# A change to a kernel

A Trainium2 kernel in raw Bass. Each change is traced through the code before it is run; then its result is given, and at the end why.

## The inputs

The reference program's inputs, by name, type and shape:

~~~text
x: float32 [12500, 16]
src: int32 [400000]
dst: int32 [400000]
edge_attr_8: float32 [400000, 8]
L1_gnn_node_enc_w0: float32 [16, 64]
L1_gnn_node_enc_b0: float32 [64]
L1_gnn_node_enc_w1: float32 [64, 64]
L1_gnn_node_enc_b1: float32 [64]
L1_gnn_node_enc_g: float32 [64]
L1_gnn_node_enc_beta: float32 [64]
L1_gnn_edge_enc_w0: float32 [8, 64]
L1_gnn_edge_enc_b0: float32 [64]
L1_gnn_edge_enc_w1: float32 [64, 64]
L1_gnn_edge_enc_b1: float32 [64]
L1_gnn_edge_enc_g: float32 [64]
L1_gnn_edge_enc_beta: float32 [64]
L1_gnn_edge_blk_w0: float32 [2, 192, 64]
L1_gnn_edge_blk_b0: float32 [2, 64]
L1_gnn_edge_blk_w1: float32 [2, 64, 64]
L1_gnn_edge_blk_b1: float32 [2, 64]
L1_gnn_edge_blk_g: float32 [2, 64]
L1_gnn_edge_blk_beta: float32 [2, 64]
L1_gnn_node_blk_w0: float32 [2, 128, 64]
L1_gnn_node_blk_b0: float32 [2, 64]
L1_gnn_node_blk_w1: float32 [2, 64, 64]
L1_gnn_node_blk_b1: float32 [2, 64]
L1_gnn_node_blk_g: float32 [2, 64]
L1_gnn_node_blk_beta: float32 [2, 64]
L1_gnn_dec_w0: float32 [64, 64]
L1_gnn_dec_b0: float32 [64]
L1_gnn_dec_w1: float32 [64, 16]
L1_gnn_dec_b1: float32 [16]
~~~

## The kernel

This version passes the check below. Parts that the changes do not touch are left out, as marked.

~~~python
from contextlib import ExitStack, contextmanager
import concourse.bass as bass
from concourse import mybir
ALU = mybir.AluOpType
ACT = mybir.ActivationFunctionType
AX_X = mybir.AxisListType.X
F32 = mybir.dt.float32
BF16 = mybir.dt.bfloat16
I32 = mybir.dt.int32
U32 = mybir.dt.uint32
P = 128
N_NODES, N_EDGES, X_DIM, E_DIM, D, OUT_DIM, STEPS = 12500, 400000, 16, 8, 64, 16, 2
TILES = 4
CHUNK = TILES * P
ROUND = 2 * CHUNK
# ... lines 16 to 19 left out
NODES = 2 * NT * NODE_TILE
HI = NODES // P
N_TABLE = P * -(-(N_NODES + 1) // P)
# ... lines 23 to 28 left out
ONE_AT = X_DIM
DEG_ROW = XROW + X_DIM
LAST_BASE = WIN * (-(-N_NODES // WIN))
BLOCK_E = P * P
QUAD = 4
FAST_ROUNDS = QUAD * -(-N_EDGES // (QUAD * ROUND))
FAST_BLOCKS = -(-FAST_ROUNDS * ROUND // BLOCK_E)
WINDOWS = -(-N_NODES // WIN)
SLOT_CHUNKS = -(-N_EDGES // CHUNK) + WINDOWS
MAX_BLOCKS = -(-SLOT_CHUNKS * CHUNK // BLOCK_E)
SLOTS = MAX_BLOCKS * BLOCK_E
MAX_ROUNDS = SLOTS // ROUND
# ... lines 41 to 46 left out
LIST_BLOCKS = 3
EARLY = LIST_BLOCKS * BLOCK_E // ROUND
AHEAD = 50
NHI = N_TABLE // P
# ... lines 51 to 79 left out
def wait(eng, sem, slot, per=1):
# ... lines 81 to 87 left out
def every_round(pool, body, count_sb, first=0):
# ... lines 89 to 94 left out
def gather_sender_x(pool, n, gr, idx_all, table, g_in):
    if n >= QUAD:
        pool.wait_ge(g_in[n % QUAD], n // QUAD * 128)
    for j in range(8):
        pool.indirect_dma_start(
            out=gr[:, n % RING, j, :], out_offset=None, in_=table,
            in_offset=bass.IndirectOffsetOnAxis(ap=idx_all[:, 8 * n + j:8 * n + j + 1].bitcast(U32), axis=0),
        ).then_inc(g_in[n % QUAD], 16)
def rounds_and_nodes(eng, body, count_sb, first=1):
# ... lines 104 to 127 left out
def gnn_kernel(nc, x, src, dst, edge_attr, w, out):
    with ExitStack() as ctx:
        def sb(name, shape, dt=F32):
            return ctx.enter_context(nc.sbuf_tensor(name, shape, dt))
        def dram(name, shape, dt=F32):
            return nc.dram_tensor(name, shape, dt, kind="Internal").ap()
        src_d = dram("src_slots", (SLOTS,), I32)
        dst_d = dram("dst_slots", (SLOTS,), I32)
        attr_d = dram("attr_slots", (SLOTS, E_DIM))
        base_d = dram("window_base", (2 * MAX_ROUNDS,), I32)
        local_d = dram("local_dst", (SLOTS,), BF16)
        digit_d = dram("src_digits", (2, EARLY, ROUND), BF16)
        xh_d = dram("normed_x", (N_TABLE, X_DIM))
        xg_d = dram("sender_x", (N_TABLE, X_DIM))
# ... lines 142 to 144 left out
        x2_d = dram("node_x", (NT, P, 2 * TILES * X_DIM))
        edge_d = dram("edge_state", (MAX_ROUNDS, P, CHUNK))
        part_f = sb("part_f", [P, 1])
        part64 = sb("part64", [P, 1])
        row_f = sb("row_f", [P, P])
        row_bf = sb("row_bf", [P, P], BF16)
        ident = sb("ident", [P, P])
# ... lines 152 to 169 left out
        agg = sb("agg", [P, NODES])
        buf = dict(
            part=sb("n_part", [XROW + XG, 2, NODE_TILE]), was=sb("n_was", [P, NODE_TILE]), h=sb("n_h", [P, NODE_TILE]),
            sq=sb("n_sq", [P, 8, D]), t=sb("n_t", [P, TILES, 2, D]), new=sb("n_new", [P, NODE_TILE]), hd=sb("n_hd", [P, NODE_TILE]),
            stage=[sb(f"n_stage{q}", [P, TILES, 2, D]) for q in range(2)], xin=sb("n_xin", [P, 2, TILES, X_DIM]),
            x2=sb("n_x2", [P, 2, TILES, X_DIM]), xh=sb("n_xh", [P, 2, TILES, X_DIM]), xs=sb("n_xs", [P, 2, TILES, X_DIM]),
            hn=sb("n_hn", [P, TILES, 2, X_DIM]), ht=sb("n_ht", [32, NODE_TILE]), res=sb("n_res", [P, 2, TILES, OUT_DIM]),
            **{k: sb("n_" + k, [P, 8]) for k in ("din", "mean", "var", "dev", "red", "sd", "rs")})
        base_sb = sb("base_sb", [1, 2 * MAX_ROUNDS], I32)
        count_sb = sb("count_sb", [1, 5], I32)
        deg = sb("deg", [P, P])
        aw_raw = [sb(f"aw_raw{s}", [D, D]) for s in range(STEPS)]
        late = ctx.enter_context(semaphores(nc, "late_"))
# ... lines 183 to 190 left out
        def load_weights(pool):
# ... lines 192 to 212 left out
            load(dec_b1[:, :], w["dec_b1"].rearrange("(a d) -> a d", a=1).broadcast_to([P, OUT_DIM]))
# ... lines 214 to 227 left out
        with ExitStack() as c1:
# ... lines 229 to 232 left out
            n_full = N_EDGES // CHUNK // P
            n_more = N_EDGES // CHUNK - n_full * P
            n_rest = N_EDGES % CHUNK
            xp = c1.enter_context(nc.sbuf_tensor("xp", [P, P, X_DIM], F32))
            hx = c1.enter_context(nc.sbuf_tensor("hx", [P, P, X_DIM], F32))
            chunk_i = c1.enter_context(nc.sbuf_tensor("chunk_i", [P, n_full + 1, CHUNK], I32))
            chunk_f = c1.enter_context(nc.sbuf_tensor("chunk_f", [P, n_full + 1, CHUNK], F32))
            rest_i = c1.enter_context(nc.sbuf_tensor("rest_i", [1, n_rest], I32))
# ... lines 241 to 246 left out
            need_i = c1.enter_context(nc.sbuf_tensor("need_i", [P, n_full + 2], I32))
            need = c1.enter_context(nc.sbuf_tensor("need", [P, n_full + 2], F32))
            no_node = c1.enter_context(nc.sbuf_tensor("no_node", [P, D], F32))
            sqx = c1.enter_context(nc.sbuf_tensor("sqx", [P, P, X_DIM], F32))
            red = c1.enter_context(nc.sbuf_tensor("red_x", [P, P], F32))
            rinv = c1.enter_context(nc.sbuf_tensor("rinv_x", [P, P], F32))
            far_ps = c1.enter_context(nc.psum_tensor("far_ps", [P, 512], F32))
            iota_i = c1.enter_context(nc.sbuf_tensor("iota_i", [P, P], I32))
            iota_p = c1.enter_context(nc.sbuf_tensor("iota_p", [P, 1], I32))
            tmp = c1.enter_context(nc.sbuf_tensor("tmp", [P, P], F32))
            hi_p = c1.enter_context(nc.sbuf_tensor("hi_p", [P, 1], F32))
            pad_s = c1.enter_context(nc.sbuf_tensor("pad_s", [P, 1024], I32))
            pad_t = c1.enter_context(nc.sbuf_tensor("pad_t", [P, 1024], I32))
# ... lines 260 to 262 left out
            with nc.Block() as block:
                @block.sync
                def _(sp):
                    sp.dma_start(chunk_i[:, 0:n_full, :], dst[0:n_full * P * CHUNK].rearrange(
                        "(k p e) -> p k e", p=P, e=CHUNK)).then_inc(s_dst, 16)
                    sp.wait_ge(s_pad, 1)
                    sp.dma_start(chunk_i[0:n_more, n_full, :], dst[n_full * P * CHUNK:N_EDGES - n_rest].rearrange(
                        "(p e) -> p e", e=CHUNK)).then_inc(s_dst, 16)
# ... lines 271 to 280 left out
                    sp.dma_start(xh_d.rearrange("(p q) c -> p q c", q=P), hx[0:NHI, :, :]).then_inc(s_zeros, 16)
                    sp.wait_ge(s_zeros, 80)
                @block.scalar
                def _(act):
                    q = N_EDGES // P
                    act.dma_start(src_d[0:N_EDGES].rearrange("(p q) -> p q", p=P),
                                  src.rearrange("(p q) -> p q", p=P)).then_inc(s_cp, 16)
                    act.dma_start(dst_d[0:N_EDGES].rearrange("(p q) -> p q", p=P),
# ... lines 289 to 291 left out
                    act.dma_start(src_d[N_EDGES:].rearrange("(p q) -> p q", p=P), pad_s[:, 0:q]).then_inc(s_cp, 16)
                    act.dma_start(dst_d[N_EDGES:].rearrange("(p q) -> p q", p=P), pad_t[:, 0:q]).then_inc(s_cp, 16)
# ... lines 294 to 296 left out
                    act.dma_start(base_d.rearrange("(a c) -> a c", a=1), dst_d.rearrange("(c e) -> e c", e=CHUNK)[0:1, :],
                                  allow_slow_non_contiguous=True).then_inc(s_cp, 16)
                    act.wait_ge(s_var, 1)
                    nc.scalar.activation(rinv[:, :], red[:, :], ACT.Sqrt, bias=eps_c[:, 0:1], scale=1.0 / X_DIM).then_inc(s_dev, 1)
# ... lines 301 to 320 left out
                def _(dve):
# ... lines 322 to 330 left out
                    step(v.tensor_copy(row_f[:, :], iota_i[:, :]))
                    step(v.tensor_copy(row_bf[:, :], iota_i[:, :]))
                    step(v.tensor_copy(part_f[:, :], iota_p[:, :]))
                    step(v.tensor_scalar(ident[:, :], row_f[:, :], part_f[:, 0:1], None, ALU.is_equal))
                    step(v.tensor_scalar(hi_p[:, :], part_f[:, :], 64.0, None, ALU.is_ge))
                    step(v.scalar_tensor_tensor(part64[:, :], hi_p[:, :], -64.0, part_f[:, :], ALU.mult, ALU.add))
                    step(v.tensor_scalar(tmp[:, :], row_f[:, :], 64.0, None, ALU.is_ge))
                    step(v.tensor_scalar(mean_w[:, :], tmp[:, :], hi_p[:, 0:1], 1.0 / D, ALU.is_equal, ALU.mult))
# ... lines 339 to 348 left out
                    step(v.memset(need[0:1, n_full + 1:], float(READY_STEP * (N_EDGES // CHUNK) - READY_LESS)))
# ... lines 350 to 356 left out
                    step(v.scalar_tensor_tensor(high[:, :], low[:, :], float(WIN), high[:, :], ALU.mult, ALU.max))
                    step(v.tensor_tensor(need[:, :], need[:, :], first_f[:, :], ALU.subtract))
                    step(v.scalar_tensor_tensor(high[:, :], need[:, :], float(WIN), high[:, :], ALU.mult, ALU.max))
# ... lines 360 to 365 left out
                    for i, (fast, most) in enumerate(((FAST_ROUNDS // QUAD, MAX_ROUNDS // QUAD), (FAST_BLOCKS, MAX_BLOCKS), (0, NT - 1))):
                        step(v.tensor_scalar(count_f[:, i + 1:i + 2], count_f[:, 0:1], float(most - fast), None, ALU.mult))
                    step(v.tensor_scalar(count_f[:, 4:5], count_f[:, 3:4], -1.0, float(NT - 1), ALU.mult, ALU.add))
                    step(v.tensor_copy(count_sb[:, :], count_f[:, :]))
                @block.tensor
                def _(pe):
                    pe.wait_ge(s_far, 1)
                    nc.tensor.matmul(far_ps[0:1, 0:P], far[:, 0:1], ident[:, :], start=True, stop=True).then_inc(s_far_row, 1)
        sort_by_window(nc, src, dst, edge_attr, src_d, dst_d, attr_d, base_d, count_sb, row_f, part_f, ident, s_at)
        idx_all = sb("idx_all", [P, MAX_ROUNDS * 8], I32)
# ... lines 376 to 382 stand in the diff
        parts_of = lambda mlp: b1_parts[:, VEC.index(mlp), :, :].rearrange("p j d -> p (j d)")
        nodes = dict(nc=nc, buf=buf, agg=agg, vecs=vecs, ident=ident, eps_c=eps_c, one_bf=one_bf)
        first_layer(nc, idx_all, loc_all, gr, g_in, take_ok, attr_d, xg_d, edge_d, base_sb, agg, enc_w0, w1["edge_enc"], parts_of("edge_enc"), one_bf, sum_g, ident,
                    row_f, vecs, eps_c, count_sb, raw, s_at, dict(
                        nodes, mlp="node_enc", w_in=nenc_w0, w_mid=w1["node_enc"], b1=parts_of("node_enc"), x=x, x2_d=x2_d,
                        new_d=node_d[0], proj=proj_w[0], tables=(ps_d[0], pr_d[0])))
        ring.close()
        for s in range(STEPS):
# ... lines 391 to 396 left out
            edge_step(nc, idx_all, loc_all, local_d, edge_d, ps_d[s], pr_d[s], base_sb, agg, ew0[s], w1[f"edge_blk{s}"],
                      parts_of(f"edge_blk{s}"), one_bf, ident, row_f, part64, vecs, eps_c, f"edge_blk{s}", s < STEPS - 1, count_sb, work)
def sort_by_window(nc, src, dst, edge_attr, src_d, dst_d, attr_d, base_d, count_sb, row_f, part_f, ident, s_at):
    with ExitStack() as ctx:
        def sb(name, shape, dt=F32):
            return ctx.enter_context(nc.sbuf_tensor("so_" + name, shape, dt))
        def ps(name):
            return ctx.enter_context(nc.psum_tensor("so_ps_" + name, [P, 512], F32))
        sem = ctx.enter_context(semaphores(nc, "so_"))
        W = 2 * P
        N_TILES = N_EDGES // P
        FILL = 8
        src_all, dst_all = sb("src_all", [P, N_TILES], I32), sb("dst_all", [P, N_TILES], I32)
        win_f = sb("win_f", [P, N_TILES])
        row_i, row_w = sb("row_i", [P, 2 * MAX_ROUNDS], I32), sb("row_w", [P, 2 * MAX_ROUNDS])
        ones = sb("ones", [P, P])
        before = sb("before", [P, P])
        fill_s, fill_t = (sb(k, [P, SLOTS // P // FILL], I32) for k in ("fill_s", "fill_t"))
        fill_a = sb("fill_a", [P, E_DIM * SLOTS // P // FILL])
        onehot, picked = sb("onehot", [P, W]), sb("picked", [P, W])
        size_i, size_f = sb("size_i", [P, 2], I32), sb("size_f", [P, 2])
# ... lines 418 to 420 left out
        base = sb("base", [1, 2 * MAX_ROUNDS], I32)
        base_f = sb("base_f", [1, 2 * MAX_ROUNDS])
        pos_f, pos = sb("pos_f", [P, 1]), sb("pos", [P, 1], I32)
        s_val, d_val, a_val = sb("s_val", [P, 1], I32), sb("d_val", [P, 1], I32), sb("a_val", [P, E_DIM])
# ... lines 425 to 432 left out
        with nc.Block() as block:
            @block.sync
            def _(sp):
                sort = sp.value_load(count_sb[0:1, 0:1], min_val=0, max_val=1)
                with sp.If(sort > 0):
# ... lines 438 to 441 left out
                    for table, fill in ((src_d, fill_s), (dst_d, fill_t)):
# ... lines 443 to 448 left out
                    sp.dma_start(base_d.rearrange("(a c) -> a c", a=1), base[:, :]).then_inc(base_out, 16)
# ... lines 450 to 463 left out
            def _(pool):
                sort = pool.value_load(count_sb[0:1, 0:1], min_val=0, max_val=1)
                with pool.If(sort > 0):
# ... lines 467 to 472 left out
                    def body(t):
# ... lines 474 to 476 left out
                        for table, value, arrived in ((src_d.rearrange("(e a) -> e a", a=1), s_val, put[0]),
                                                      (dst_d.rearrange("(e a) -> e a", a=1), d_val, put[1]),
# ... lines 479 to 486 left out
            def _(pe):
                sort = pe.value_load(count_sb[0:1, 0:1], min_val=0, max_val=1)
                with pe.If(sort > 0):
# ... lines 490 to 504 left out
                    for q in range(2):
                        nc.tensor.matmul(rank_ps[0:1, P * q:P * q + P], start[:, q:q + 1], ident[:, :], start=True, stop=True)
# ... lines 507 to 521 left out
            def _(dve):
                v = nc.vector
                sort = dve.value_load(count_sb[0:1, 0:1], min_val=0, max_val=1)
                with dve.If(sort > 0):
# ... lines 526 to 533 left out
                    step(v.tensor_scalar(before[:, :], row_f[:, :], part_f[:, 0:1], None, ALU.is_gt))
                    step(v.tensor_scalar(win_f[:, :].bitcast(I32), dst_all[:, :], 6, None, ALU.logical_shift_right))
                    step(v.tensor_copy(win_f[:, :], win_f[:, :].bitcast(I32)))
                    def bins(t):
                        v.tensor_scalar(onehot[:, :], row_w[:, 0:W], win_f[:, bass.ds(t, 1)], None,
                                        ALU.is_equal).then_inc(onehot_ok, 1)
# ... lines 540 to 545 left out
                    step(v.tensor_scalar(size_i[:, :], size_i[:, :], CHUNK - 1, None, ALU.add))
                    step(v.tensor_scalar(size_i[:, :], size_i[:, :], CHUNK.bit_length() - 1, None, ALU.logical_shift_right))
# ... lines 548 to 554 left out
                    step(v.tensor_scalar(cursor[:, :], rank_ps[0:1, 0:W], float(CHUNK), None, ALU.mult))
                    for half in range(2):
                        step(v.tensor_scalar(base_f[:, MAX_ROUNDS * half:MAX_ROUNDS * half + MAX_ROUNDS],
                                             base_ps[half][0:1, 0:MAX_ROUNDS], float(WIN), float(-WIN), ALU.mult, ALU.add))
                    v.tensor_scalar(base[:, :], base_f[:, :], float(LAST_BASE), None, ALU.min).then_inc(based, 1)
                    def place(t, first):
# ... lines 561 to 567 left out
                        v.tensor_copy(d_val[:, :], dst_all[:, bins_at])
                        bins(t)
                        dve.wait_ge(ranked, t + 1)
                        v.tensor_tensor(picked[:, :], onehot[:, :], rank_ps[:, 0:W], ALU.mult).then_inc(pos_step, 1)
                        dve.wait_ge(pos_step, t * 2 + 1)
                        v.tensor_reduce(pos_f[:, :], picked[:, :], AX_X, ALU.add).then_inc(pos_step, 1)
                        dve.wait_ge(pos_step, t * 2 + 2)
                        v.tensor_copy(pos[:, :], pos_f[:, :]).then_inc(pos_ok, 1)
                        v.tensor_tensor(cursor[:, :], cursor[:, :], more_ps[0:1, 0:W], ALU.add).then_inc(curs_ok, 1)
# ... lines 577 to 583 stand in the diff
            return ctx.enter_context(nc.sbuf_tensor("el_" + name, shape, dt))
        sem = ctx.enter_context(semaphores(nc, "el_"))
        C_BLOCK = BLOCK_E // CHUNK
        base_row = sb("base_row", [MAX_BLOCKS, C_BLOCK], I32)
        base_f = sb("base_f", [MAX_BLOCKS, C_BLOCK, TILES])
        minus_base = sb("minus_base", [P, MAX_BLOCKS])
        srow = sb("srow", [P, P], I32)
        drow = sb("drow", [P, P], I32)
# ... lines 592 to 594 left out
        s_lo = sb("s_lo", [P, P], I32)
        s_hi = sb("s_hi", [P, P], I32)
        GT = 16
        G = P // GT
        lo_b = sb("lo_b", [P, P, 2], BF16)
        hi_b = sb("hi_b", [P, P, 2], BF16)
        digits_c = sb("digits_c", [P, LIST_BLOCKS, 2, P], BF16)
        hx = sb("hx", [P, P, X_DIM])
# ... lines 603 to 610 stand in the diff
        zeros = sb("zeros", [P, P], BF16)
        zero_col = sb("zero_col", [P, 1])
# ... lines 613 to 628 stand in the diff
        def later(k):
            return not (isinstance(k, int) and k == 0)
        with nc.Block() as block:
            @block.gpsimd
            def _(pool):
                for n in range(AHEAD):
                    if n < EARLY and n % per_block == 0:
                        pool.wait_ge(lists_ok, n // per_block + 1)
                    elif n == EARLY:
                        pool.wait_ge(lists_ok, LIST_BLOCKS + 1)
                        pool.wait_ge(rows_out, 32)
                    gather_sender_x(pool, n, gr, idx_all, xh_d if n < EARLY else xg_d, g_in)
            @block.sync
            def _(sp):
                sp.dma_start(base_row[:, :], base_d.rearrange("(k c) -> k c", k=MAX_BLOCKS)).then_inc(base_in, 16)
                sp.dma_start(base_sb[0:1, :], base_d.rearrange("(a c) -> a c", a=1)).then_inc(base_in, 16)
                def rows(k):
                    at = bass.ds(k, 1)
# ... lines 647 to 650 left out
                    sp.dma_start(srow[:, :], src_d.rearrange("(k t p) -> k t p", p=P, t=P)[at].rearrange(
                        "a t p -> (a t) p")).then_inc(rows_in, 16)
                    sp.dma_start(drow[:, :], dst_d.rearrange("(k t p) -> k t p", p=P, t=P)[at].rearrange(
                        "a t p -> (a t) p")).then_inc(rows_in, 16)
                def store(k):
                    at = bass.ds(k, 1)
                    sp.wait_ge(lists_ok, k + 1)
                    held(sp, passed)
                    sp.dma_start(local_d.rearrange("(k t p) -> k t p", p=P, t=P)[at].rearrange(
                        "a t p -> (a t) p"), local_bf[:, :]).then_inc(lists_out, 16)
                def store_digits(k):
                    sp.wait_ge(split_ok, k + 1)
                    for q in range(2):
                        sp.dma_start(digit_d[q, per_block * k:per_block * k + per_block, :].rearrange("r (t p) -> (r t) p", p=P),
# ... lines 665 to 673 stand in the diff
                    store_digits(k - 1)
                    store(k - 1)
                sp.dma_start(hx[0:NHI, :, :], xh_d.rearrange("(p q) c -> p q c", q=P)).then_inc(hx_in, 16)
                blocks = load_count(sp, count_sb, "blocks")
                with sp.Fori(LIST_BLOCKS + 1, blocks) as k:
                    rows(k)
                    store(k - 1)
                store(blocks - 1)
                sp.wait_ge(digits_out, LIST_BLOCKS * 32)
                for r in range(3):
                    spread(r)
                for k, q in enumerate(half_cols):
                    sp.wait_ge(rows_ok, k + 1)
                    sp.dma_start(xg_d.rearrange("(p q) c -> p q c", q=P)[:, q, :], hx[0:NHI, q, :]).then_inc(rows_out, 16)
                for r in range(3, EARLY):
                    spread(r)
                sp.wait_ge(lists_out, blocks * 16)
                held(sp, passed)
                sp.wait_ge(rows_out, 32)
            @block.scalar
            def _(act):
                def body(k):
                    act.wait_ge(rows_in, k * 32 + 32)
                    if later(k):
# ... lines 698 to 704 stand in the diff
                    nc.scalar.activation(local_bf[:, :], local_f[:, :], ACT.Copy)
                    act.wait_ge(tr_done, k + 1)
                    nc.scalar.activation(idx_all[:, bass.ds(k * P, P)], t_ps[:, 0:P], ACT.Copy)
                    nc.scalar.activation(loc_all[:, bass.ds(k * P, P)], t_ps[:, P:2 * P], ACT.Copy).then_inc(lists_ok, 1)
                act.wait_ge(base_turned, 1)
                nc.scalar.activation(minus_base[:, :], t_ps[:, 0:MAX_BLOCKS], ACT.Copy).then_inc(base_ok, 1)
                act.wait_ge(base_ok, 1)
                body(0)
                nc.scalar.activation(agg[:, :], zero_col[:, 0:1].broadcast_to([P, NODES]), ACT.Copy).then_inc(agg_zero, 1)
                blocks = load_count(act, count_sb, "blocks")
                with act.Fori(1, blocks) as k:
                    body(k)
                act.wait_ge(agg_zero, 1)
                act.wait_ge(most_ok, 1)
                nc.scalar.activation(rs[:, :], rs[:, :], ACT.Sqrt).then_inc(root_ok, 1)
            @block.vector
# ... lines 721 to 731 stand in the diff
                v.tensor_scalar(base_sb[:, :], base_sb[:, :], LAST_BASE, None, ALU.min).then_inc(base_made, 1)
                def one_hot(to, of, n, g):
                    at = of[:, GT * g:GT * g + GT, :]
                    return v.tensor_tensor(to[:, :].rearrange("p (t a b) -> p t a b", t=GT, b=2),
                                           row_bf[:, 0:n].rearrange("p (t a b) -> p t a b", t=1, b=2).broadcast_to([P, GT, n // 2, 2]),
                                           at.rearrange("p t (a b) -> p t a b", a=1).broadcast_to([P, GT, n // 2, 2]), ALU.is_equal)
                def body(k):
                    dve.wait_ge(rows_in, k * 32 + 32)
                    v.tensor_scalar(s_lo[:, :], srow[:, :], 127, None, ALU.bitwise_and)
                    v.tensor_scalar(s_hi[:, :], srow[:, :], 7, None, ALU.logical_shift_right).then_inc(digits, 1)
                    dve.wait_ge(digits, k + 1)
                    v.tensor_copy(lo_b[:, :, :], s_lo[:, :].rearrange("p (t b) -> p t b", b=1).broadcast_to([P, P, 2]))
                    v.tensor_copy(hi_b[:, :, :], s_hi[:, :].rearrange("p (t b) -> p t b", b=1).broadcast_to([P, P, 2])).then_inc(digits_ok, 1)
                    if isinstance(k, int):
                        v.tensor_copy(digits_c[:, k, 0, :], s_lo[:, :])
                        v.tensor_copy(digits_c[:, k, 1, :], s_hi[:, :]).then_inc(split_ok, 1)
                    dve.wait_ge(digits_ok, k + 1)
                    for g in range(G):
                        if g >= 2 or later(k):
                            dve.wait_ge(hist, k * G + (g - 1))
                        one_hot(one_lo[g % 2], lo_b, P, g)
                        one_hot(one_hi[g % 2], hi_b, NHI, g).then_inc(onehots, 1)
                blocks = load_count(dve, count_sb, "blocks")
                for k in range(LIST_BLOCKS):
                    body(k)
                with dve.Fori(LIST_BLOCKS, blocks) as k:
# ... lines 758 to 764 stand in the diff
                dve.wait_ge(inverse_ok, 1)
                dve.wait_ge(hx_in, 16)
                for q in half_cols:
                    v.tensor_tensor(hx[0:NHI, q, :], hx[0:NHI, q, :], rs[0:NHI, q].rearrange("p (r j) -> p r j", j=1).broadcast_to(
                        [NHI, P // 2, X_DIM]), ALU.mult).then_inc(rows_ok, 1)
                k = [0]
                def step(ins):
                    k[0] += 1
                    ins.then_inc(part_step, 1)
                    dve.wait_ge(part_step, k[0])
                of = rs
                for i in range(3):
                    step(v.tensor_copy(r_parts[:, i, :], of[:, :]))
                    if i < 2:
                        step(v.tensor_tensor(left[:, :], of[:, :], r_parts[:, i, :], ALU.subtract))
# ... lines 780 to 786 stand in the diff
                                    ALU.is_equal).then_inc(hot_ok, 1)
# ... lines 788 to 803 stand in the diff
                        hot(r + 1)
                    pick(r)
                    if r % per_block == 2 and r > per_block:
                        scale(r // per_block - 1)
                scale(LIST_BLOCKS - 1)
                dve.wait_ge(scaled, LIST_BLOCKS)
            @block.tensor
            def _(pe):
# ... lines 812 to 818 stand in the diff
                    if later(k):
                        pe.wait_ge(lists_ok, k)
                    else:
                        pe.wait_ge(base_ok, 1)
                    nc.tensor.transpose(t_ps[:, 0:P], srow_f[:, :], ident[:, :])
                    nc.tensor.transpose(t_ps[:, P:2 * P], local_f[:, :], ident[:, :]).then_inc(tr_done, 1)
                    for g in range(G):
                        pe.wait_ge(onehots, k * G + (g + 1))
                        for j in range(GT):
                            hi, lo = (t[g % 2][:, n * j:n * j + n] for t, n in ((one_hi, NHI), (one_lo, P)))
                            ins = nc.tensor.matmul(d_ps[0:NHI, 0:P], hi, lo, start=False, stop=False, skip_group_check=True)
                        ins.then_inc(hist, 1)
                blocks = load_count(pe, count_sb, "blocks")
                body(0)
                with pe.Fori(1, blocks) as k:
                    body(k)
                nc.tensor.matmul(d_ps[0:NHI, 0:P], zeros[:, 0:NHI], zeros[:, :], start=False, stop=True,
                                 skip_group_check=True).then_inc(deg_ok, 1)
                def look(r):
# ... lines 838 to 865 stand in the diff
    dve_step(v.tensor_reduce(red, t_in, AX_X, ALU.add))
    dve_step(v.tensor_scalar(red, red, 1.0 / X_DIM, None, ALU.mult))
    dve_step(v.tensor_tensor(h, t_in, bc(red), ALU.subtract))
    dve_step(v.tensor_tensor(sq, h, h, ALU.mult))
    ins = v.tensor_reduce(red, sq, AX_X, ALU.add)
    if var_ok is None:
        dve_step(ins)
    else:
        ins.then_inc(var_ok, 1)
    act_step(lambda: nc.scalar.activation(rinv, red, ACT.Sqrt, bias=eps_c[:, 0:1], scale=1.0 / X_DIM))
    dve_step(v.reciprocal(rinv, rinv))
    dve_step(v.tensor_tensor(h, h, bc(rinv), ALU.mult))
# ... lines 878 to 882 left out
class NodeTiles:
    def __init__(self, nc, sem, n_ps, more_ps, buf, agg, vecs, ident, eps_c, one_bf, mlp, w_in, w_mid, b1, w_agg=None, proj=None, tables=None,
                 x=None, x2_d=None, was_d=None, new_d=None, dec=None):
        self.nc, self.n_ps, self.buf, self.agg, self.vecs, self.ident, self.eps_c, self.one_bf = (
            nc, n_ps, buf, agg, vecs, ident, eps_c, one_bf)
# ... lines 888 to 892 left out
        (self.in_ok, self.part_ok, self.part_in, self.din_ok, self.root_ok, self.var_ok, self.dev_ok, self.hn_ok, self.tin_ok, self.ht_ok,
         self.pre, self.h_ok, self.y_ok, self.red_ok, self.sd_ok, self.t_ok, self.turned, self.new_ok, self.o_ok, self.copied,
         self.last_copied, self.hpre, self.hd_ok, self.out_ok, self.dstep, self.hstep, self.y_in, self.sq_ok, self.r_ok) = (sem("n_" + k) for k in (
             "was_in", "part_ok", "part_turned", "din_ok", "root_ok", "var_ok", "dev_ok", "hn_ok", "tin_ok", "ht_ok",
# ... lines 897 to 913 left out
    def act_part(self, act, j):
        r = slice(XROW, XROW + XG) if self.first else slice(0, XROW + XG)
        for q in range(2):
            ins = self.nc.scalar.activation(self.buf["part"][r, q, :], self.agg[r, node_cols(j, q)], ACT.Copy)
        ins.then_inc(self.part_ok, 1)
    def act_root(self, act, u):
        wait_u(act, self.din_ok, u)
        self.nc.scalar.activation(self.buf["dev"][:, :], self.buf["din"][:, :], ACT.Sqrt).then_inc(self.root_ok, 1)
    def act_dev(self, act, u):
        wait_u(act, self.var_ok, u)
        self.nc.scalar.activation(self.buf["dev"][:, :], self.buf["var"][:, :], ACT.Sqrt, bias=self.eps_c[:, 0:1],
                                  scale=1.0 / X_DIM).then_inc(self.dev_ok, 1)
# ... lines 926 to 953 left out
    def pe_part(self, pe, u):
# ... lines 955 to 957 left out
        for q in range(2):
            for i in range(TILES):
                k = XG * (TILES * q + i)
                ins = self.nc.tensor.matmul(self.n_ps[:, k:k + XG], self.buf["part"][r, q, P * i:P * i + P], self.ident[r, r],
                                            start=True, stop=True)
        ins.then_inc(self.part_in, 1)
    def pe_turn_in(self, pe, u):
        wait_u(pe, self.hn_ok, u)
        for i in range(TILES):
            ins = self.nc.tensor.transpose(self.n_ps[0:32, P * i:P * i + P],
                                           self.buf["hn"][:, i, :, :].rearrange("p q c -> p (q c)"), self.ident[:, :])
# ... lines 969 to 990 left out
    def pe_turn(self, pe, u):
        wait_u(pe, self.t_ok, u)
        for i in range(TILES):
            ins = self.nc.tensor.transpose(self.n_ps[:, P * i:P * i + P], self.buf["t"][:, i, :, :].rearrange("p q d -> p (q d)"),
                                           self.ident[:, :])
# ... lines 996 to 1020 left out
    def dve_din(self, dve, u):
        wait_u(dve, self.part_in, u)
        dve.wait_ge(self.out_ok, u * (16 * self.n_out) + 16 * self.n_out)
        self.nc.vector.tensor_scalar(self.buf["din"][:, :], self.n_ps[:, 0:8 * XG].rearrange("p (k c) -> p k c", c=XG)[
            :, :, X_DIM:X_DIM + 1].rearrange("p k c -> p (k c)"), 1.0, None, ALU.max).then_inc(self.din_ok, 1)
    def dve_x(self, dve, u):
# ... lines 1027 to 1032 left out
        bc = lambda k: b[k][:, :].rearrange("p (r j) -> p r j", j=1).broadcast_to([P, 8, X_DIM])
        wait_u(dve, self.root_ok, u)
        step(v.reciprocal(b["rs"][:, :], b["dev"][:, :]))
        step(v.tensor_tensor(flat("xs"), self.n_ps[:, 0:8 * XG].rearrange("p (k c) -> p k c", c=XG)[:, :, 0:X_DIM], bc("rs"), ALU.mult))
# ... lines 1037 to 1039 left out
        step(v.tensor_scalar(b["mean"][:, :], b["mean"][:, :], 1.0 / X_DIM, None, ALU.mult))
        step(v.tensor_tensor(flat("xh"), flat("x2"), bc("mean"), ALU.subtract))
        step(v.tensor_tensor(flat("xs"), flat("xh"), flat("xh"), ALU.mult))
        step(v.tensor_reduce(b["var"][:, :], flat("xs"), AX_X, ALU.add))
        dve.sem_inc(self.var_ok, 1)
    def dve_hn(self, dve, u):
# ... lines 1046 to 1049 left out
        v.tensor_tensor(b["xh"][:, :, :, :].rearrange("p q i c -> p (q i) c"), b["xh"][:, :, :, :].rearrange("p q i c -> p (q i) c"),
                        b["rs"][:, :].rearrange("p (r j) -> p r j", j=1).broadcast_to([P, 8, X_DIM]), ALU.mult).then_inc(self.hstep, 1)
# ... lines 1052 to 1056 left out
    def dve_squares(self, dve, u):
# ... lines 1058 to 1062 left out
        v.tensor_tensor(b["sq"][:, :, :], y, y_sb, ALU.mult).then_inc(self.sq_ok, 1)
        wait_u(dve, self.sq_ok, u)
        v.tensor_reduce(b["red"][:, :], b["sq"][:, :, :], AX_X, ALU.add).then_inc(self.red_ok, 1)
    def dve_scaled(self, dve, u):
# ... lines 1067 to 1070 left out
        v.tensor_tensor(b["t"][:, :, :, :].rearrange("p i q d -> p (i q) d"), self.n_ps[:, :].rearrange("p (k d) -> p k d", d=D),
                        b["rs"][:, :].rearrange("p (k d) -> p k d", d=1).broadcast_to([P, 8, D]), ALU.mult).then_inc(self.t_ok, 1)
    def dve_new(self, dve, u):
# ... lines 1074 to 1077 left out
        ins = v.tensor_scalar(b["new"][:, :], self.n_ps[:, :], self.col("g"), self.col("beta"), ALU.mult, ALU.add)
# ... lines 1079 to 1088 left out
    def dve_result(self, dve, u):
# ... lines 1090 to 1096 left out
        v.tensor_tensor(flat, flat, self.dec[2][:, :].rearrange("p (a c) -> p a c", a=1).broadcast_to([P, 8, OUT_DIM]),
# ... lines 1098 to 1218 left out
def first_layer(nc, idx_all, loc_all, gr, g_in, take_ok, attr_d, xg_d, edge_d, base_sb, agg, enc_w0, w_mid, b1_parts, one_bf, sum_g, ident, row_f, vecs, eps_c, count_sb, raw, s_at, work):
    with ExitStack() as ctx:
        def sb(name, shape, dt=F32):
            return ctx.enter_context(nc.sbuf_tensor("fl_" + name, shape, dt))
        def many(k, name, shape, dt=F32):
            return [sb(f"{name}{i}", shape, dt) for i in range(k)]
        def ps(name):
            return ctx.enter_context(nc.psum_tensor("fl_" + name, [P, 512], F32))
        sem = ctx.enter_context(semaphores(nc, "fl_"))
# ... lines 1228 to 1231 left out
        e = many(QUAD, "e", [P, CHUNK])
        attr_t = many(2, "attr_t", [64, P])
        h = many(2, "h", [P, CHUNK])
# ... lines 1235 to 1239 left out
        y_ps = ctx.enter_context(nc.psum_tensor("fl_yps", [P, 2, 512], F32))
# ... lines 1241 to 1256 left out
        with nc.Block() as block:
# ... lines 1258 to 1275 left out
            def _(pool):
                def body(n):
                    if n >= RING:
                        pool.wait_ge(take_ok, n - RING + 1)
                    gather_sender_x(pool, n, gr, idx_all, xg_d, g_in)
                every_round(pool, body, count_sb, AHEAD)
            @block.tensor
            def _(pe):
# ... lines 1284 to 1305 left out
                def turn_in(n):
                    landed(pe, attr_in, n)
                    held(pe, passed)
                    nc.tensor.transpose(at_ps[0:64, 0:P], attr[n.b][:, :, :].rearrange("p j c -> p (j c)"),
                                        ident[:, :]).then_inc(turned_in, 1)
# ... lines 1311 to 1322 left out
                def turn(n):
# ... lines 1324 to 1326 left out
                    for i in range(TILES):
                        ins = nc.tensor.transpose(t_ps[:, P * i:P * i + P], t[n.b][:, i, :, :].rearrange("p c d -> p (c d)"),
                                                  ident[:, :])
# ... lines 1330 to 1416 left out
            def _(dve):
# ... lines 1418 to 1422 left out
                def one_hots(n):
                    if not n.exists():
                        return
                    v.tensor_tensor(ohb[n.b][:, :, :], keys[:, 0:WIN].rearrange("p (j w) -> p j w", j=1).broadcast_to([P, 8, WIN]),
                                    loc_all[:, bass.ds(n.n * 8, 8)].rearrange("p (j w) -> p j w", w=1).broadcast_to([P, 8, WIN]),
                                    ALU.is_equal).then_inc(oh_ok, 1)
                def normed(n):
# ... lines 1430 to 1436 left out
                    for to in (t[n.b][:, :, :, :], gx[n.b][:, :, :, 0:D]):
                        ins = v.tensor_tensor(to.rearrange("p i c d -> p c i d"), y_all.rearrange("p c (i d) -> p c i d", d=D),
                                              rs[:, :].rearrange("p (c i d) -> p c i d", c=2, d=1).broadcast_to([P, 2, TILES, D]), ALU.mult)
                    ins.then_inc(t_ok, 1)
                def take(n):
# ... lines 1442 to 1445 left out
                    v.tensor_copy(gx[n.b][:, :, :, D:D + X_DIM].rearrange("p i c d -> p c i d"),
                                  gr[:, bass.ds((n.m & (RING // QUAD - 1)) * QUAD + n.b, 1), :, :].rearrange(
                                      "p a (c i) d -> p (a c) i d", i=TILES)).then_inc(take_ok, 1)
                def add_sums(n):
                    if not n.exists():
                        return
                    at = [dve.value_load(base_sb[0:1, bass.ds(n.n * 2 + c, 1)], min_val=0, max_val=LAST_BASE) for c in range(2)]
                    wait(dve, sum_ok, n)
                    wait(dve, added, n.back(1))
                    for c, done in enumerate((one_added, added)):
                        a = agg[0:XROW + XG, bass.ds(at[c], WIN)]
# ... lines 1457 to 1459 left out
                        v.scalar_tensor_tensor(a, of, sum_g[:, 0:1], a, ALU.mult, ALU.add).then_inc(done, 1)
                def finish(n):
# ... lines 1462 to 1465 left out
                    v.tensor_scalar(e[n.b][:, :], t_ps[:, :], col("g"), col("beta"), ALU.mult, ALU.add).then_inc(e_ok, 1)
# ... lines 1467 to 1482 left out
                def centre(names):
                    cols = [VEC.index(name) for name in names]
                    for i, name in zip(cols, names):
                        step(v.tensor_reduce(wmean[:, i:i + 1], w1[name][:, :], AX_X, ALU.add))
                        step(v.tensor_scalar(wmean[:, i:i + 1], wmean[:, i:i + 1], -1.0 / D, None, ALU.mult))
# ... lines 1488 to 1491 left out
                def centre_bias(names):
                    for name in names:
                        c = vcol(name, "b1")
                        step(v.tensor_tensor(vecs[:, c:c + 1], vecs[:, c:c + 1], vmean[:, c:c + 1], ALU.subtract))
                        step(v.tensor_scalar(diag[VEC.index(name)][:, :], ident[0:D, 0:D], vecs[0:D, c:c + 1], None, ALU.mult))
                def bias_parts(name, of):
                    m = VEC.index(name)
                    left, part, rest = of, part_bf[:, D * m:D * m + D], rest_b[:, D * m:D * m + D]
                    for r in range(3):
                        q = slice(32 * r, 32 * r + 1)
                        step(v.tensor_copy(part, left))
                        step(v.tensor_copy(all_b1[q, m, :, :], part[q, :].rearrange("p (j d) -> p j d", j=1).broadcast_to([1, 8, D])))
# ... lines 1504 to 1562 left out
def edge_step(nc, idx_all, loc_all, local_d, edge_d, ps_d, pr_d, base_sb, agg, w_in, w_mid, b1_parts, one_bf, ident, row_f, part64,
              vecs, eps_c, mlp, keep, count_sb, work):
    with ExitStack() as ctx:
        tag = mlp + "_"
        def sb(name, shape, dt=F32):
            return ctx.enter_context(nc.sbuf_tensor(tag + name, shape, dt))
        def many(k, name, shape, dt=F32):
            return [sb(f"{name}{i}", shape, dt) for i in range(k)]
        def ps(name):
            return ctx.enter_context(nc.psum_tensor(tag + name, [P, 512], F32))
        sem = ctx.enter_context(semaphores(nc, tag))
# ... lines 1574 to 1598 left out
        with nc.Block() as block:
            @block.sync
            def _(sp):
# ... lines 1602 to 1605 left out
                def operands(n):
                    if not n.exists():
                        return
                    at = [sp.value_load(base_sb[0:1, bass.ds(n.n * 2 + c, 1)], min_val=0, max_val=LAST_BASE) for c in range(2)]
                    wait(sp, pre, n.back(4))
                    for c in range(2):
                        q = slice(64 * c, 64 * c + 64)
                        sp.dma_start(dlb[n.b][q, :], local_v[bass.ds(n.n, 1), c, :].broadcast_to([64, CHUNK])).then_inc(dlb_in[n.b], 16)
                    for c in range(2):
                        q = slice(64 * c, 64 * c + 64)
                        sp.dma_start(win[n.b][q, q], pr_d[bass.ds(at[c], WIN), :]).then_inc(win_in[n.b], 16)
# ... lines 1617 to 1739 left out
            def _(dve):
                v = nc.vector
                def one_hots(n):
                    landed(dve, dlb_in, n, 32)
                    wait(dve, pre, n.back(2))
                    v.tensor_tensor(oha[n.half][:, :], dlb[n.b][:, :], keys[:, WIN:WIN + 1].broadcast_to([P, CHUNK]),
                                    ALU.is_equal).then_inc(oha_ok, 1)
                    v.tensor_tensor(ohb[n.b][:, :, :], keys[:, 0:WIN].rearrange("p (j w) -> p j w", j=1).broadcast_to([P, 8, WIN]),
                                    loc_all[:, bass.ds(n.n * 8, 8)].rearrange("p (j w) -> p j w", w=1).broadcast_to([P, 8, WIN]),
                                    ALU.is_equal).then_inc(ohb_ok, 1)
                def normed(n):
# ... lines 1751 to 1757 left out
                    v.tensor_tensor(t[n.b][:, :, :, :].rearrange("p i c d -> p c i d"), y_all.rearrange("p c (i d) -> p c i d", d=D),
                                    rs[:, :].rearrange("p (c i d) -> p c i d", c=2, d=1).broadcast_to([P, 2, TILES, D]), ALU.mult).then_inc(t_ok, 1)
                def add_sums(n):
                    if not n.exists():
                        return
                    at = [dve.value_load(base_sb[0:1, bass.ds(n.n * 2 + c, 1)], min_val=0, max_val=LAST_BASE) for c in range(2)]
                    wait(dve, sum_ok, n)
                    wait(dve, added, n.back(1))
                    for c, done in enumerate((one_added, added)):
# ... lines 1767 to 1769 left out
                        v.scalar_tensor_tensor(a, agg_ps[D * c:D * c + D, 0:WIN], col("g")[D * c:D * c + D, :], a,
                                               ALU.mult, ALU.add).then_inc(done, 1)
                def finish(n):
# ... lines 1773 to 1776 left out
                    v.scalar_tensor_tensor(new[n.b][:, :], t_ps[:, :], col("g"), e[n.b][:, :], ALU.mult, ALU.add).then_inc(new_ok, 1)
# ... lines 1778 to 1815 left out
~~~

## The check

Each version is built for the chip and then run in the instruction-level simulator with its race detector on. The run must end, and the outputs must be finite and agree with the reference within bounds. A version can fail by a data race, a semaphore race, a deadlock, NaN or inf, wrong values, a read of memory that it has not written, or a refusal by the build. The simulator fills memory that was never written with NaN and refuses most reads of bytes that still belong to an earlier tile.

## Change 1, to the kernel above

~~~diff
--- before.py
+++ after.py
@@ -376,7 +376,7 @@
         loc_all = sb("loc_all", [P, MAX_ROUNDS * 8], BF16)
         ring = ctx.enter_context(ExitStack())
         gr = ring.enter_context(nc.sbuf_tensor("gather_ring", [P, RING, 8, X_DIM], F32))
-        edge_lists(nc, src_d, dst_d, base_d, local_d, digit_d, xh_d, xg_d, base_sb, deg, row_bf, part_f, ident, count_sb, agg,
+        edge_lists(nc, src_d, dst_d, base_d, local_d, digit_d, xh_d, xg_d, base_sb, deg, row_f, row_bf, part_f, ident, count_sb, agg,
                    idx_all, loc_all, gr, g_in)
         raw = dict(w1=w1, wmean=wmean, vecs=vecs, vmean=vmean, mean_w=mean_w, ew0=ew0, aw_raw=aw_raw, agg_w=agg_w, b1_parts=b1_parts,
                    one_bf=one_bf, sum_g=sum_g, s_ld=s_ld, weights_landed=16 * n_ld[0])
@@ -577,7 +577,7 @@
                     place(0, True)
                     with dve.Fori(1, N_TILES) as t:
                         place(t, False)
-def edge_lists(nc, src_d, dst_d, base_d, local_d, digit_d, xh_d, xg_d, base_sb, deg, row_bf, part_f, ident, count_sb, agg, idx_all, loc_all,
+def edge_lists(nc, src_d, dst_d, base_d, local_d, digit_d, xh_d, xg_d, base_sb, deg, row_f, row_bf, part_f, ident, count_sb, agg, idx_all, loc_all,
                gr, g_in):
     with ExitStack() as ctx:
         def sb(name, shape, dt=F32):
@@ -603,8 +603,8 @@
         rs, left = sb("rs", [P, P]), sb("left", [P, P])
         r_parts = sb("r_parts", [P, 3, P], BF16)
         hi_bc = [sb(f"hi_bc{i}", [P, ROUND], BF16) for i in range(3)]
-        lo_bc = [sb(f"lo_bc{i}", [P, ROUND], BF16) for i in range(3)]
-        one_f = sb("one_f", [P, 1])
+        lo_i, lo_e, fac = sb("lo_i", [P, EARLY * 8], I32), sb("lo_e", [P, EARLY * 8]), sb("fac", [P, EARLY * 8])
+        unsummed = sb("unsummed", [P, 2, 8, P], BF16)
         busy = sb("busy", [P, CHUNK], BF16)
         one_lo = [sb(f"one_lo{i}", [P, GT * P], BF16) for i in range(2)]
         one_hi = [sb(f"one_hi{i}", [P, GT * NHI], BF16) for i in range(2)]
@@ -613,16 +613,14 @@
         t_ps = ctx.enter_context(nc.psum_tensor("el_tps", [P, 512], F32))
         d_ps = ctx.enter_context(nc.psum_tensor("el_dps", [P, 512], F32))
         z_ps = [ctx.enter_context(nc.psum_tensor(f"el_zps{i}", [P, 2, 512], F32)) for i in range(2)]
-        fac_ps = [ctx.enter_context(nc.psum_tensor(f"el_facps{i}", [P, 512], F32)) for i in range(2)]
         hi_hot = [one_hi[i][:, 0:ROUND] for i in range(2)]
-        picked = [one_lo[i][:, :].bitcast(F32) for i in range(2)]
         base_in, base_made, base_turned, base_ok, rows_in, rows_f, digits, digits_ok, tr_done, lists_ok, lists_out, onehots, hist, zero_ok, deg_ok = (
             sem(k) for k in ("base_in", "base_made", "base_turned", "base_ok", "rows_in", "rows_f", "digits", "digits_ok", "transposed", "lists_ok", "lists_out",
                              "onehots", "hist", "zero_ok", "deg_ok"))
         passed, agg_zero = sem("passed"), sem("agg_zero")
-        split_ok, digits_out, hx_in, most_ok, root_ok, inverse_ok, rows_ok, rows_out, part_step, parts_ok, hot_ok, z_ok, picked_ok, fac_ok, scaled = (
+        split_ok, digits_out, hx_in, most_ok, root_ok, inverse_ok, rows_ok, rows_out, part_step, parts_ok, hot_ok, z_ok, picked_ok, lo_step, scaled = (
             sem(k) for k in ("split_ok", "digits_out", "hx_in", "most_ok", "root_ok", "inverse_ok", "rows_ok", "rows_out", "part_step",
-                             "parts_ok", "hot_ok", "z_ok", "picked_ok", "fac_ok", "scaled"))
+                             "parts_ok", "hot_ok", "z_ok", "picked_ok", "lo_step", "scaled"))
         bc_in = [sem(f"bc_in{i}") for i in range(3)]
         half_cols = [slice(P // 2 * k, P // 2 * k + P // 2) for k in range(2)]
         per_block = BLOCK_E // ROUND
@@ -665,9 +663,8 @@
                                      digits_c[:, k, q, :]).then_inc(digits_out, 16)
                 def spread(r):
                     if r >= 3:
-                        sp.wait_ge(picked_ok, r - 2)
+                        sp.wait_ge(hot_ok, r - 2)
                     sp.dma_start(hi_bc[r % 3][0:NHI, :], digit_d[1, r:r + 1, :].broadcast_to([NHI, ROUND])).then_inc(bc_in[r % 3], 16)
-                    sp.dma_start(lo_bc[r % 3][:, :], digit_d[0, r:r + 1, :].broadcast_to([P, ROUND])).then_inc(bc_in[r % 3], 16)
                 rows(0)
                 for k in range(1, LIST_BLOCKS + 1):
                     rows(k)
@@ -698,7 +695,7 @@
                         act.wait_ge(tr_done, k)
                         act.wait_ge(lists_out, k * 16)
                     else:
-                        act.wait_ge(zero_ok, 5)
+                        act.wait_ge(zero_ok, 4)
                     nc.scalar.activation(srow_f[:, :], srow[:, :], ACT.Copy)
                     nc.scalar.activation(local_f[:, :], drow[:, :], ACT.Identity, bias=minus_base[:, bass.ds(k, 1)]).then_inc(rows_f, 1)
                     act.wait_ge(rows_f, k + 1)
@@ -721,11 +718,10 @@
             def _(dve):
                 v = nc.vector
                 v.memset(zeros[:, :], 0.0).then_inc(zero_ok, 1)
-                v.memset(one_f[:, :], 1.0).then_inc(zero_ok, 1)
                 v.memset(busy[:, :], 1.0).then_inc(zero_ok, 1)
                 v.memset(deg[:, :], 0.0).then_inc(zero_ok, 1)
                 v.memset(zero_col[:, :], 0.0).then_inc(zero_ok, 1)
-                dve.wait_ge(zero_ok, 5)
+                dve.wait_ge(zero_ok, 4)
                 dve.wait_ge(base_in, 32)
                 v.tensor_scalar(base_f[:, :, :], base_row[:, :].rearrange("p (c t) -> p c t", t=1).broadcast_to([MAX_BLOCKS, C_BLOCK, TILES]),
                                 float(LAST_BASE), -1.0, ALU.min, ALU.mult).then_inc(base_made, 1)
@@ -758,7 +754,7 @@
                     body(k)
                 dve.wait_ge(deg_ok, 1)
                 v.tensor_copy(deg[0:NHI, :], d_ps[0:NHI, 0:P]).then_inc(zero_ok, 1)
-                dve.wait_ge(zero_ok, 6)
+                dve.wait_ge(zero_ok, 5)
                 v.tensor_scalar(rs[:, :], deg[:, :], 1.0, None, ALU.max).then_inc(most_ok, 1)
                 dve.wait_ge(root_ok, 1)
                 v.reciprocal(rs[:, :], rs[:, :]).then_inc(inverse_ok, 1)
@@ -780,7 +776,7 @@
                     of = left
                 dve.sem_inc(parts_ok, 1)
                 def hot(r):
-                    dve.wait_ge(bc_in[r % 3], r // 3 * 32 + 32)
+                    dve.wait_ge(bc_in[r % 3], r // 3 * 16 + 16)
                     if r >= 2:
                         dve.wait_ge(z_ok, r - 1)
                     v.tensor_scalar(hi_hot[r % 2][0:NHI, :], hi_bc[r % 3][0:NHI, :], part_f[0:NHI, 0:1], None,
@@ -788,16 +784,25 @@
                 def pick(r):
                     dve.wait_ge(z_ok, r + 1)
                     if r >= 2:
-                        dve.wait_ge(fac_ok, r - 1)
-                    v.scalar_tensor_tensor(picked[r % 2], lo_bc[r % 3][:, :], part_f[:, 0:1],
-                                           z_ps[r % 2][:, :, :].rearrange("p c e -> p (c e)"), ALU.is_equal, ALU.mult).then_inc(picked_ok, 1)
+                        dve.wait_ge(picked_ok, r - 1)
+                    for j in range(8):
+                        at = 8 * r + j
+                        ins = v.scalar_tensor_tensor(unsummed[:, r % 2, j, :], row_f[:, :], lo_e[:, at:at + 1],
+                                                     z_ps[r % 2][:, j // TILES, P * (j % TILES):P * (j % TILES) + P], ALU.is_equal, ALU.mult,
+                                                     accum_out=fac[:, at:at + 1])
+                    ins.then_inc(picked_ok, 1)
                 def scale(k):
-                    dve.wait_ge(fac_ok, per_block * k + per_block)
+                    dve.wait_ge(picked_ok, per_block * k + per_block)
                     for b in range(QUAD):
                         dve.wait_ge(g_in[b], per_block // QUAD * (k + 1) * 128)
                     rows = gr[:, per_block * k:per_block * k + per_block, :, :].rearrange("p r j c -> p (r j) c")
-                    v.tensor_tensor(rows, rows, fac_ps[k % 2][:, 0:P].rearrange("p (r j) -> p r j", j=1).broadcast_to([P, P, X_DIM]),
+                    v.tensor_tensor(rows, rows, fac[:, P * k:P * k + P].rearrange("p (r j) -> p r j", j=1).broadcast_to([P, P, X_DIM]),
                                     ALU.mult).then_inc(scaled, 1)
+                dve.wait_ge(lists_ok, LIST_BLOCKS)
+                v.tensor_scalar(lo_i[:, :], idx_all[:, 0:EARLY * 8], P - 1, None, ALU.bitwise_and).then_inc(lo_step, 1)
+                dve.wait_ge(lo_step, 1)
+                v.tensor_copy(lo_e[:, :], lo_i[:, :]).then_inc(lo_step, 1)
+                dve.wait_ge(lo_step, 2)
                 hot(0)
                 for r in range(EARLY):
                     if r + 1 < EARLY:
@@ -812,7 +817,7 @@
                 pe.wait_ge(base_made, 1)
                 nc.tensor.transpose(t_ps[:, 0:MAX_BLOCKS], base_f[:, :, :].rearrange("p c t -> p (c t)"),
                                     ident[0:MAX_BLOCKS, 0:MAX_BLOCKS]).then_inc(base_turned, 1)
-                pe.wait_ge(zero_ok, 5)
+                pe.wait_ge(zero_ok, 4)
                 nc.tensor.matmul(d_ps[0:NHI, 0:P], zeros[:, 0:NHI], zeros[:, :], start=True, stop=False, skip_group_check=True)
                 def body(k):
                     pe.wait_ge(rows_f, k + 1)
@@ -838,28 +843,16 @@
                     pe.wait_ge(hot_ok, r + 1)
                     if r >= 2:
                         pe.wait_ge(picked_ok, r - 1)
-                    for c in range(2):
+                    for j in range(8):
                         for i in range(3):
-                            ins = nc.tensor.matmul(z_ps[r % 2][:, c, :], r_parts[0:NHI, i, :], hi_hot[r % 2][0:NHI, CHUNK * c:CHUNK * c + CHUNK],
-                                                   start=i == 0, stop=i == 2)
+                            ins = nc.tensor.matmul(z_ps[r % 2][:, j // TILES, P * (j % TILES):P * (j % TILES) + P],
+                                                   hi_hot[r % 2][0:NHI, P * j:P * j + P], r_parts[0:NHI, i, :], start=i == 0, stop=i == 2)
                     ins.then_inc(z_ok, 1)
-                def total(r):
-                    pe.wait_ge(picked_ok, r + 1)
-                    k, at = r // per_block, 8 * (r % per_block)
-                    if k >= 2 and at == 0:
-                        pe.wait_ge(scaled, k - 1)
-                    for j in range(8):
-                        ins = nc.tensor.matmul(fac_ps[k % 2][:, at + j:at + j + 1], picked[r % 2][:, P * j:P * j + P], one_f[:, :],
-                                               start=True, stop=True)
-                    ins.then_inc(fac_ok, 1)
                 for _ in range(30):
                     nc.tensor.matmul(z_ps[1][:, 1, :], busy[:, 0:P], busy[:, :], start=True, stop=True)
                 pe.wait_ge(parts_ok, 1)
-                look(0)
                 for r in range(EARLY):
-                    if r + 1 < EARLY:
-                        look(r + 1)
-                    total(r)
+                    look(r)
 def norm_rows(nc, dve_step, act_step, h, t_in, sq, red, rinv, eps_c, n, var_ok=None):
     v = nc.vector
     bc = lambda a: a.rearrange("p (r j) -> p r j", j=1).broadcast_to([P, n, X_DIM])
~~~

### Trace

1. The diff, hunk by hunk.
- The call and signature of `edge_lists` gain `row_f`.
- Buffers `lo_bc` and `one_f` go. `lo_i`, `lo_e`, `fac` (each [128, 384]) and `unsummed` (bf16 [128, 2, 8, 128]) arrive.
- PSUM `fac_ps` (2 banks) and the alias `picked` go. Semaphore `fac_ok` becomes `lo_step`.
- `spread` loses its low-digit DMA and waits on `hot_ok` instead of `picked_ok`.
- The `zero_ok` thresholds drop by one, with the `one_f` memset gone.
- `hot` expects 16 per trip on `bc_in`. `pick` becomes eight instructions with `accum_out`. `scale` waits on `picked_ok` and reads `fac`. A prologue builds `lo_e` from `idx_all`.
- `look` swaps its matmul operands. `total` is removed, and the PE loop is `look(r)` alone.

2. Names and constants. CHUNK = 512, ROUND = 1024, BLOCK_E = 16384, so per_block = 16, EARLY = 48 and EARLY*8 = 384. NHI = 12544/128 = 98. `row_f` is written in the first block by `step(v.tensor_copy(row_f[:, :], iota_i[:, :]))`, and `sort_by_window` already takes the same object. It is fp32 [P, P] and nothing printed here rewrites it. Positional order in call and signature agrees: `deg, row_f, row_bf, part_f`.

3. Space. Removed: 3*2048 + 4 = 6148 bytes per partition. Added: 3*1536 + 4096 = 8704. Growth is 2556 bytes, and the full total cannot be formed from the printed lines. PSUM falls from eight banks (t, d, four z, two fac) to six.

4. `zero_ok`. The vector engine now increments for zeros, busy, deg and zero_col, which makes 4. Scalar, tensor and vector waits all say 4. The later copy into `deg` makes 5, and `dve.wait_ge(zero_ok, 5)` follows. Could a waiter pass early, with one memset missing? The total before the copy is exactly 4, so all four are needed.

5. Does column 8r+j of `idx_all` belong to the same slots as matmul j of round r? Block k holds slot 16384k + 128t + p in `srow[t, p]`. The transpose puts it at `idx_all[p, 128k + t]`. Round r, part j, element p is slot 1024r + 128j + p, so t = 8(r mod 16) + j and the column is 128k + 8(r mod 16) + j = 8r + j. For r = 17, j = 3: slot base 17792, k = 1, t = 11, column 139 = 8*17 + 3. The indices match, and they match `gather_sender_x`.

6. Prologue ordering. `dve.wait_ge(lists_ok, LIST_BLOCKS)` requires three increments. Each sits on the `loc_all` copy, behind the `idx_all` copy on the scalar engine, a strict FIFO. Blocks 0, 1, 2 fill columns 0 to 383, exactly those read. Later blocks write columns from 384 on, so they do not touch the read. `lo_i` is I32 with `bitwise_and` 127, the same kind of instruction as the one for `s_lo`. The wait on `lo_step` 1 orders the cast and 2 orders `pick`. The vector engine had already passed `deg_ok`, so no cycle forms.

7. `spread` and `hot`. Buffer r%3 was last read by `hot(r-3)`, the (r-2)th `hot_ok` increment, and `sp.wait_ge(hot_ok, r - 2)` demands it. For r = 3 it needs 1, for r = 47 it needs 45. Each `bc_in` now gets 16 per trip: `hot(3)` waits 32, `hot(47)` waits 15*16+16 = 256, and slot 2 sees 16 DMAs. Two DMAs cannot be in flight on one semaphore, because `hot(r-3)` waited for the earlier one before incrementing.

8. `look`. `hi_hot[0:98, 128j:128j+128]` is the stationary operand and `r_parts[0:98, i, :]` the moving one, both bf16. The output is [slot, low digit] of `rs[hi(slot), lo]`, 128 fp32 columns, four groups to a bank. Does `start` at j = 1 damage j = 0? The Trainium skill's PSUM page says `first_mm` clears bits, not data, over the bank. Group j = 0 has received all three parts by then, and matmuls complete in program order. Its values stay.

9. `pick` operands. Input 0 is `row_f` in SBUF, the scalar `lo_e[:, at:at+1]` is fp32 [P, 1], and input 1 is a [128, 128] PSUM slice. Only one tensor input comes from PSUM. Exactly one column satisfies the equality, since the low digit lies in 0..127, so the sum is the wanted factor plus zeros. `unsummed` is bf16 but in SBUF, where PSUM's word rule for narrow writes does not apply, and nothing reads it. Is the sum rounded by that? `fac` is fp32 and the engine computes in fp32. Whether the builder objects to a bf16 main output beside an fp32 accumulator, and which reduction it selects for this instruction, the Trainium skill does not say; the accumulating destination itself is full precision.

10. Loop handshakes by hand. `hot(0)`; r = 0: `hot(1)`, then `pick(0)` waits `z_ok` 1, supplied by `look(0)` after `hot_ok` 1. `look(1)` needs `hot_ok` 2. r = 1: `hot(2)` waits `z_ok` 1, and `pick(1)` waits 2. `look(2)` rewrites `z_ps[0]` after `picked_ok` 1, the end of `pick(0)`. At r = 20, `look(20)` waits `picked_ok` 19, meaning `pick(18)`, whose bank pair is the same. At r = 47 no `hot(48)` runs, and `pick(47)` waits `z_ok` 48. No wait exceeds what will arrive.

11. Is one increment on the eighth instruction enough for the other seven? The vector queue is strict FIFO, but issue order alone would not show completion for a following read. Here the increment is attached to the last of eight like-shaped instructions, and a held or pipelined successor does not finish before its predecessors in that one datapath. `digits` uses this pattern for `s_lo` and `s_hi`. The eight write separate `unsummed` rows and separate `fac` columns, so they do not depend on each other. Reuse of `unsummed[:, r % 2]` sits behind `dve.wait_ge(picked_ok, r - 1)`, the end of `pick(r-2)`.

12. Bank sharing. While `pick(r)` reads pair r%2, the tensor engine may run `look(r+1)` on the other pair. Each pair is two whole banks. The 30 busy matmuls write `z_ps[1]` before `look(1)` on the same queue, and the first vector read of that pair waits `z_ok` 2.

13. Removed waits. `fac_ok` guarded `picked`, which is gone. `scaled` on the tensor side guarded `fac_ps` reuse; `fac` has a column per part and is never reused. `hi_hot` reuse still waits `z_ok`: `hot(r)` after r-1 increments, so `look(r-2)` is finished. First use of `one_hi` as `hi_hot` follows `deg_ok`, which sits behind all histogram matmuls.

14. `scale`. At r = 18, `scale(0)` waits `picked_ok` 16, already met. At r = 34, `scale(1)` waits 32. After the loop `scale(2)` waits 48 and reads columns 256 to 383. The shape `fac[:, P*k:P*k+P]` viewed as [P, 128, 1] and broadcast to [P, 128, 16] matches `rows` of 16*8 entries. The `g_in` waits are unchanged. The closing `dve.wait_ge(scaled, LIST_BLOCKS)` drains the work.

15. Weighing. No order, count or index comes out wrong. The riskiest new access is the read of `fac` in `scale`, written by the accumulator outputs; `dve.wait_ge(picked_ok, per_block * k + per_block)` closes it. What stays uncertain is the treatment of `accum_out` with a bf16 main output (refusal or altered values), and the small growth in space. The forecast is a pass.

Verdict before the run: it passes the check (chance of passing: 83 in 100).

### Result

The version passed the check. It also gave the right result on a Trainium2 chip.

## Why change 1 passed

A near version failed with a data race:

~~~text
RaceCondition: Single-core race (core 0)
WRITE(el_junk) without proper synchronization with prior op WRITE(el_junk) which is DVE instruction #572, but this WRITE is only synchronized with DVE instructions through #570.
[cut]
~~~

From that version to this one:

~~~diff
--- before.py
+++ after.py
@@ -605,5 +605,5 @@
         hi_bc = [sb(f"hi_bc{i}", [P, ROUND], BF16) for i in range(3)]
         lo_i, lo_e, fac = sb("lo_i", [P, EARLY * 8], I32), sb("lo_e", [P, EARLY * 8]), sb("fac", [P, EARLY * 8])
-        junk = sb("junk", [P, P])
+        unsummed = sb("unsummed", [P, 2, 8, P], BF16)
         busy = sb("busy", [P, CHUNK], BF16)
         one_lo = [sb(f"one_lo{i}", [P, GT * P], BF16) for i in range(2)]
@@ -784,7 +784,9 @@
                 def pick(r):
                     dve.wait_ge(z_ok, r + 1)
+                    if r >= 2:
+                        dve.wait_ge(picked_ok, r - 1)
                     for j in range(8):
                         at = 8 * r + j
-                        ins = v.scalar_tensor_tensor(junk[:, :], row_f[:, :], lo_e[:, at:at + 1],
+                        ins = v.scalar_tensor_tensor(unsummed[:, r % 2, j, :], row_f[:, :], lo_e[:, at:at + 1],
                                                      z_ps[r % 2][:, j // TILES, P * (j % TILES):P * (j % TILES) + P], ALU.is_equal, ALU.mult,
                                                      accum_out=fac[:, at:at + 1])
~~~

The riskiest place is the discarded main output of the eight instructions in `pick`. Only `fac` is wanted, yet each instruction also writes 128 columns per partition.

Here the target is `unsummed[:, r % 2, j, :]`. Within a round the eight targets are disjoint. A half is reused two rounds later, behind `dve.wait_ge(picked_ok, r - 1)`. For r = 2 that needs 1, the increment on the last instruction of `pick(0)`. `look(r)` also waits for `picked_ok` at `r - 1` before it raises `z_ok`, so that order appears to hold through the tensor engine as well; a version without the explicit wait alone was not run.

In the near version all eight wrote `junk[:, :]` with no wait between them. The message names two writes of `el_junk`, the earlier being DVE instruction #572, with synchronization only through #570. The pair is likely j = 0 and j = 1 of `pick(0)`: `z_ok` 1 proves `hot(0)` finished, and `hot(1)` comes before the first write.

The deciding rule comes from the message: program order on the vector queue does not order two writes of the same bytes. `scale` reads `fac` only after `dve.wait_ge(picked_ok, per_block * k + per_block)`.

The trace in hindsight. The forecast was right. Step 11 decided it: the eight instructions write separate `unsummed` rows and separate `fac` columns, and reuse of a half waits for `pick(r-2)`. The near version also had separate `fac` columns; what it lacked was the separate main output rows and the wait before their reuse. The recounts agree: 6148 bytes removed, 8704 added, column 139, and waits of 256 and 48. Step 11's claim that a successor "does not finish before its predecessors in that one datapath" rests on reasoning about the engine, not on a printed rule. The result settles the doubts of steps 9 and 15: the build accepts `accum_out` with a bf16 main output, the values of `fac` are good enough, and the space suffices.

To carry over. When one vector instruction is split into several that each write a throwaway main output beside an accumulator, check that unwaited neighbours write disjoint bytes and that each reuse follows a semaphore wait that covers the earlier write, or an explicit drain, even if nothing reads the output.
